# A change to a kernel

A Trainium2 kernel in raw Bass for eight cores. Each change is traced through the code before it is run; then its result is given, and at the end why.

## The inputs

From the reference program:

~~~python
kernel_name = 'mk_seq_preln_d1_jaxref_1024_7ed302'
def setup_inputs(seed: int = 0):
    np.random.seed(seed)
    _w = jnp.asarray
    def _L0_attn_setup():
        import jax, jax.numpy as jnp
        import numpy as np
        H = 16
        LN_EPS = 1e-05
        def _layernorm(x, g, b):
            mu = jnp.mean(x, axis=-1, keepdims=True)
            var = jnp.mean(jnp.square(x - mu), axis=-1, keepdims=True)
            return (x - mu) * jax.lax.rsqrt(var + LN_EPS) * g + b
        key = jax.random.key(seed)
        ks = jax.random.split(key, 4)
        B, T, D = (32, 1024, 1024)
        s = 1.0 / np.sqrt(D)
        return {'x': jax.random.normal(ks[0], (B, T, D), dtype=jnp.float32), 'ln_g': jnp.ones((D,), jnp.float32), 'ln_b': jnp.zeros((D,), jnp.float32), 'Wq': jax.random.normal(ks[1], (D, D), dtype=jnp.float32) * s, 'bq': jnp.zeros((D,), jnp.float32), 'Wk': jax.random.normal(ks[2], (D, D), dtype=jnp.float32) * s, 'bk': jnp.zeros((D,), jnp.float32), 'Wv': jax.random.normal(ks[3], (D, D), dtype=jnp.float32) * s, 'bv': jnp.zeros((D,), jnp.float32)}
    _L0_attn_in = _L0_attn_setup()
    def _L0_ffn_setup():
        import jax, jax.numpy as jnp
        import numpy as np
        DIM = 1024
        HIDDEN = 3072
        SCALE = 1.0 / 127.0
        def _dequant(w_int, dtype):
            return w_int.astype(dtype) * jnp.asarray(SCALE, dtype)
        key = jax.random.key(seed)
        k_x, k_g, k_u, k_d = jax.random.split(key, 4)
        x = jax.random.normal(k_x, (4, 2048, DIM), dtype=jnp.float32)
        w_gate = jax.random.randint(k_g, (HIDDEN, DIM), -127, 128, dtype=jnp.int32)
        w_up = jax.random.randint(k_u, (HIDDEN, DIM), -127, 128, dtype=jnp.int32)
        w_down = jax.random.randint(k_d, (DIM, HIDDEN), -127, 128, dtype=jnp.int32)
        return {'x': x, 'w_gate': w_gate, 'w_up': w_up, 'w_down': w_down}
    _L0_ffn_in = _L0_ffn_setup()
    _d = {
        "L0_attn_x": _L0_attn_in["x"],
        "L0_attn_ln_g": _L0_attn_in["ln_g"],
        "L0_attn_ln_b": _L0_attn_in["ln_b"],
        "L0_attn_Wq": _L0_attn_in["Wq"],
        "L0_attn_bq": _L0_attn_in["bq"],
        "L0_attn_Wk": _L0_attn_in["Wk"],
        "L0_attn_bk": _L0_attn_in["bk"],
        "L0_attn_Wv": _L0_attn_in["Wv"],
        "L0_attn_bv": _L0_attn_in["bv"],
        "L0_ffn_w_gate": _L0_ffn_in["w_gate"],
        "L0_ffn_w_up": _L0_ffn_in["w_up"],
        "L0_ffn_w_down": _L0_ffn_in["w_down"],
    }
    _x0 = _d["L0_attn_x"]
    _d["L0_attn_x"] = jax.random.normal(jax.random.fold_in(jax.random.key(seed), 1), (16, 2048, 1024), dtype=_x0.dtype)
    del _x0
    return _d
~~~

## The kernel

This version passes the check below. Parts that the changes do not touch are left out, as marked.

~~~python
import numpy as np
import concourse.bass as bass
import concourse.mybir as mybir
from concourse.bass_utils import run_bass_kernel_spmd
F32 = mybir.dt.float32
BF16 = mybir.dt.bfloat16
I32 = mybir.dt.int32
AF = mybir.ActivationFunctionType
AX = mybir.AxisListType
OP = mybir.AluOpType
NCORES = 8
T = 2048
D = 1024
HID = 3072
NSEQ = 2
TOK = NSEQ * T
NCH = TOK // 128
CPS = T // 128
NDT = D // 128
NHC = HID // 128
NBLK = TOK // 512
NPAIR = NHC // 2
NSB = TOK // 1024
# ... lines 24 to 30 stand in the diff
BSUM = {1: (11, 22, OP.add), 3: (12, 22, OP.subtract), 4: (21, 11, OP.subtract),
        6: (11, 12, OP.add), 7: (21, 22, OP.add)}
APLAIN = {3: 11, 4: 22}
BPLAIN = {2: 11, 5: 22}
APLACE = {1: 0, 2: 1, 5: 2, 6: 3, 7: 4, 3: 5, 4: 6}
BPLACE = {1: 0, 3: 1, 4: 2, 6: 3, 7: 4, 2: 5, 5: 6}
WBLOCK = {11: 5, 22: 6, 12: 7, 21: 8}
class Prog:
# ... lines 39 to 56 left out
    def op(self, eng, fn, *after, signal=True):
        if not signal:
            self.queue[eng].append((_flat(after), fn, None, 0))
            return None
        h, tok = self._bump(self.SIGNAL[eng], 1)
        self.queue[eng].append((_flat(after), fn, h, 1))
        return tok
    def dma(self, eng, sem, out, in_, *after):
        h, tok = self._bump("d_" + sem, 16)
        self.queue[eng].append((_flat(after), lambda e: e.dma_start(out=out, in_=in_), h, 16))
        return tok
# ... lines 68 to 85 left out
def _flat(tokens):
    out = []
    for t in tokens:
        if t is None:
            continue
        if not isinstance(t, tuple) or not isinstance(t[0], str):
            out.extend(_flat(t))
        else:
            out.append(t)
    return out
class Slots:
    def __init__(self, n):
        self.n = n
        self.free = [[] for _ in range(n)]
def build():
    nc = bass.Bass("TRN2", target_bir_lowering=False)
    def din(name, shape, dt=F32):
        return nc.dram_tensor(name, shape, dt, kind="ExternalInput").ap()
    def scratch(name, shape, dt):
        return nc.dram_tensor(name, shape, dt, kind="Internal").ap()
    x_in = din("x", [TOK, D])
    g_in = din("ln_g", [128, NDT])
    b_in = din("ln_b", [128, NDT])
    w_in = {w: din("W" + w, [NDT, 128, D]) for w in "qkv"}
    bq_in = din("bq", [128, NDT])
    bk_in = din("bk", [D])
    bv_in = din("bv", [D])
    wgu_in = din("wgu", [NPAIR, 2, 128, 4 * 512], I32)
    wd_in = din("wd", [NPAIR, 128, 4 * 512], I32)
    ident_in = din("ident", [128, 128])
    out_hbm = nc.dram_tensor("out", [TOK, D], F32, kind="ExternalOutput").ap()
    s_wgu = scratch("s_wgu", [NPAIR, 2, 128, 7 * 512], BF16)
# ... lines 118 to 124 stand in the diff
    s_m = scratch("s_m", [NSEQ, D], F32)
    arena = nc.alloc_sbuf_tensor("arena", [128, 207 * KB], mybir.dt.uint8)
    base = nc.lookup_mloc(arena).addr
    def A(name, shape, dt, kb):
        return nc.alloc_sbuf_tensor_at(name, shape, dt, offset=base + int(kb * KB)).ap()
    ident = A("ident_f", [128, 128], F32, 0)
    ones = A("ones", [128, 128], F32, 0.5)
    identb = A("ident_b", [128, 128], BF16, 1)
    st = A("st", [128, NCH, 12], F32, 1.25)
    st3 = A("st3", [128, NCH, 6], F32, 2.75)
# ... lines 135 to 144 left out
    x0 = A("x0", [128, 2, D], F32, 16.5)
    t0 = A("t0", [128, D], F32, 24.5)
    hl0 = A("hl0", [128, 2, D], BF16, 28.5)
    kst = A("kst", [128, 2, D], F32, 32.5)
    kmax = A("kmax", [128, NSEQ, D], F32, 40.5)
    ek = A("ek", [128, 2, D], F32, 32.5)
    vs = A("vs", [128, 2, D], F32, 40.5)
    esum = A("esum", [128, D], F32, 48.5)
    qc = A("qc", [128, 2, NDT, 128], F32, 24.5)
    rb = A("rb", [128, D], F32, 32.5)
    yt = A("yt", [128, D], F32, 36.5)
    ty = A("ty", [128, D], F32, 40.5)
    nb = A("nb", [128, 4, 512], F32, 44.5)
    nsum = A("nsum", [128, 2, 512], F32, 116.5)
    npr = A("npr", [128, 2, 2, 512], BF16, 120.5)
    wb = [A(f"wb{i}", [128, 9, 512], BF16, kb) for i, kb in enumerate((160.5, 169.5, 16.5))]
    wsl = [A(f"w{i}", [128, 2, NDT, D], BF16, 52.5 + 32 * i) for i in range(2)]
    stage = A("stage", [128, 2, D], F32, 116.5)
    acc = A("acc", [128, D], F32, 124.5)
    xt = A("xt", [128, 8, 2, NDT, 128], BF16, 128.5)
    x1 = A("x1", [128, 2, D], F32, 160.5)
    wkst = A("wkst", [128, NDT, D], F32, 84.5)
    t1 = A("t1", [128, D], F32, 168.5)
    hl1 = A("hl1", [128, 2, D], BF16, 172.5)
    bk_bc = A("bk_bc", [128, D], F32, 176.5)
    bv_bc = A("bv_bc", [128, D], F32, 180.5)
# ... lines 171 to 189 stand in the diff
    pbb = [pb[6 + v].bitcast(BF16) for v in range(2)]
    P = Prog(nc)
    pfree = [[] for _ in range(8)]
    turn = [0]
    def next_bank():
        i = turn[0] % 4
# ... lines 196 to 200 left out
    def group(pairs, *after, bank=None):
        i = next_bank() if bank is None else bank
        tok = None
        for n, (lhsT, rhs) in enumerate(pairs):
            last = n == len(pairs) - 1
            tok = mm(pb[i], lhsT, rhs, n == 0, last, *((list(after) + pfree[i]) if n == 0 else ()),
                     signal=last)
        return i, tok
    def dve(fn, *after):
        return P.op("vector", fn, *after)
    def act(fn, *after):
        return P.op("scalar", fn, *after)
    def pool(fn, *after):
        return P.op("gpsimd", fn, *after)
    xs = Slots(4)
    xtok = {}
    def load_x(c, i):
        xtok[c] = P.dma("sync", f"x{i}", xbuf(i), x_in[c * 128:(c + 1) * 128, :], xs.free[i])
    load_x(0, 0)
    c_id = P.dma("gpsimd", "c0", ident, ident_in[:, :])
    c_g = P.dma("scalar", "c1", g_col, g_in[:, :])
    c_b = P.dma("scalar", "c2", b_col, b_in[:, :])
# ... lines 223 to 225 left out
    def moments(src, dst, i, *after):
        a = dve(lambda e: e.bn_stats(out=bst[:, i, 0:6], in_=src[:, 0:512]), *after, bfree[i])
        b = dve(lambda e: e.bn_stats(out=bst[:, i, 6:12], in_=src[:, 512:1024]))
# ... lines 229 to 232 left out
    def stats(c, i):
# ... lines 234 to 236 left out
        v = dve(lambda e: e.tensor_scalar(out=s[:, 3:4], in0=s[:, 1:2], scalar1=1.0 + EPS,
                                          scalar2=EPS * EPS, op0=OP.mult, op1=OP.add))
        r = act(lambda e: e.activation(out=s[:, 4:6], in_=s[:, 2:4], func=AF.Sqrt), v)
        q = dve(lambda e: e.reciprocal(out=s[:, 6:8], in_=s[:, 4:6]), r)
        n = dve(lambda e: e.tensor_scalar(out=s[:, 8:10], in0=s[:, 6:8], scalar1=s[:, 0:1],
                                          scalar2=-1.0, op0=OP.mult, op1=OP.mult), q)
        o = dve(lambda e: e.tensor_scalar_add(out=s[:, 10:11], in0=s[:, 6:7], scalar1=1.0))
        return n, o
    tbuf = (t0, t1)
    hlbuf = (hl0, hl1)
    tfree = [[], []]
    hlfree = [[], []]
    def normal(src, scale, shift, j, *after):
# ... lines 250 to 257 stand in the diff
        hl = hlbuf[j]
        out = []
        for v in range(2):
            for k in range(NDT):
                tok = P.op("tensor", lambda e, v=v, k=k: e.transpose(
                    pbb[v][:, k * 128:(k + 1) * 128], hl[:, v, k * 128:(k + 1) * 128], identb),
                    *((ready, c_idb, pfree[6 + v]) if k == 0 else ()), signal=k == NDT - 1)
            flat = dst[:, v].rearrange("p a b -> p (a b)")
            if v == 0:
                m = act(lambda e, flat=flat, v=v: e.copy(flat, pbb[v]), tok, *after)
            else:
                m = dve(lambda e, flat=flat, v=v: e.tensor_copy(out=flat, in_=pbb[v]), tok, *after)
            pfree[6 + v] = [m]
            out.append(m)
        hlfree[j] = [tok]
        return out
    stg = Slots(2)
# ... lines 275 to 277 left out
    def weight_pair(w, slot, k, buf, ld):
        hi = act(lambda e: e.activation(out=wsl[slot][:, 0, k, :], in_=buf, func=AF.Copy,
                                        scale=g_col[:, k:k + 1]), ld, c_g, wfree[slot])
        lo = dve(lambda e: e.scalar_tensor_tensor(out=wsl[slot][:, 1, k, :], in0=buf,
                                                  scalar=g_col[:, k:k + 1], in1=wsl[slot][:, 0, k, :],
                                                  op0=OP.mult, op1=OP.subtract), hi)
        wtok[w].append(lo)
# ... lines 285 to 300 left out
        stg.free[i] = [wtok[w][-1]]
    wsum = {}
    wtok = {w: [] for w in "qkv"}
    def bias_row(w, dst, src, banks=(None, None)):
# ... lines 305 to 324 left out
        pfree[i] = [m]
        accfree = [tok]
        return m
    def project(w, slot, tile, h, *after, bank=None):
        hs = slice(h * 512, (h + 1) * 512)
        pairs = []
        for k in range(NDT):
            for a, b in ((0, 0), (0, 1), (1, 0)):
                pairs.append((tile[:, a, k, :], wsl[slot][:, b, k, hs]))
        return group(pairs, wtok[w][-1], *after, bank=bank)
    wbs = Slots(3)
# ... lines 336 to 339 left out
    NPIECE = 3 * NPAIR
    def piece_load(n):
        i = n % 3
        src = wgu_in[n // 2, n % 2] if n < 2 * NPAIR else wd_in[n - 2 * NPAIR]
        wbl[n] = P.dma("gpsimd", f"wb{i}", wb[i][:, 5:9, :].rearrange("p a b -> p (a b)"), src, wbs.free[i])
    def piece_sum(n):
        buf = wb[n % 3]
        sums, place = (ASUM, APLACE) if n < 2 * NPAIR else (BSUM, BPLACE)
        wbsum[n] = [dve(lambda e, m=m, a=a, b=b, op=op: e.tensor_tensor(
            out=buf[:, place[m], :], in0=buf[:, WBLOCK[a], :], in1=buf[:, WBLOCK[b], :], op=op),
            wbl[n], wbs.free[n % 3]) for m, (a, b, op) in sums.items()]
    def piece_store(n):
        i = n % 3
        if n < 2 * NPAIR:
            t = P.dma("sync", f"wbs{i}", s_wgu[n // 2, n % 2], wb[i][:, 0:7, :].rearrange("p a b -> p (a b)"),
                      wbsum[n])
            wgu_st[n] = t
        else:
            t = P.dma("sync", f"wbs{i}", s_wd[:, :, n - 2 * NPAIR, :].transpose([1, 0, 2]), wb[i][:, 0:7, :],
# ... lines 359 to 371 stand in the diff
    c_bk = None
    def prep_a(c):
        sready[c] = stats(c, c % 4)
    def prep_b(c):
        s = st[:, c, :]
        a, nready[c] = normal(xbuf(c % 4), s[:, 7:8], s[:, 9:10], c % 2, sready[c][0])
        xs.free[c % 4] = [a]
    def prep_c(c):
        i = c % 8
        xready[c] = turned(c % 2, nready[c], xt[:, i], xts.free[i])
        xstore[c] = P.dma("gpsimd", f"xst{i}", s_xT[c],
                          xt[:, i].rearrange("p v a b -> p (v a b)"), xready[c])
    def max_done(s):
        out = []
        for h in range(2):
            i = next_bank()
            for j in range(4):
                k = 4 * h + j
                tok = P.op("tensor", lambda e, i=i, j=j, k=k: e.transpose(
                    pb[i][:, j * 128:(j + 1) * 128], kmax[:, s, k * 128:(k + 1) * 128], ident),
                    *((kmtok[s], c_id, pfree[i]) if j == 0 else ()), signal=j == 3)
            m = dve(lambda e, i=i, h=h: e.tensor_reduce(
                out=mcol[:, s, 4 * h:4 * h + 4], in_=pb[i].rearrange("p (a b) -> p a b", b=128),
                axis=AX.X, op=OP.max), tok)
            pfree[i] = [m]
            out.append(m)
        i = next_bank()
        tr = P.op("tensor", lambda e, i=i: e.transpose(pb[i][0:NDT, 0:128], mcol[:, s, :], ident),
                  out, pfree[i])
        m = dve(lambda e, i=i: e.tensor_copy(out=mrow[:, s, :], in_=pb[i][0:NDT, 0:128]), tr)
        pfree[i] = [m]
        d = P.dma("sync", f"mst{s}", s_m[s].rearrange("(k p) -> k p", p=128), mrow[:, s, :], m)
# ... lines 404 to 446 left out
    for c in range(NCH):
        s, i = divmod(c, CPS)[0], c % 8
        if c + 4 < NCH:
            load_x(c + 4, c % 4)
        if 1 <= c and c + 2 < NCH:
# ... lines 452 to 454 left out
        for h in range(2):
            hs = slice(h * 512, (h + 1) * 512)
            pi, tok = early[c][h] if c in early else project("k", 0, xt[:, i], h, xready[c])
            m = dve(lambda e, pi=pi, hs=hs, c=c: e.tensor_add(
                out=kst[:, c % 2, hs], in0=pb[pi], in1=bk_bc[:, hs]), tok, c_bk, kfree[c % 2])
            pfree[pi] = [m]
            ev.append(m)
            if h == 0 and 2 <= c and c + 1 < NCH:
                prep_c(c + 1)
        xts.free[i] = [tok, xstore[c]]
# ... lines 465 to 470 left out
                out=kmax[:, s, :], in0=kmax[:, s, :], in1=kst[:, c % 2, :]), ev, kmtok[s])
        kstore[c] = P.dma("gpsimd", f"kst{c % 2}", s_k[c * 128:(c + 1) * 128, :], kst[:, c % 2, :], ev)
        kfree[c % 2] = [kstore[c], kmtok[s]]
        if 2 <= c < 2 + NDT:
            weight_tile("v", 1, c - 2)
        if c == 2 + NDT:
# ... lines 477 to 488 stand in the diff
    estok = None
# ... lines 490 to 502 stand in the diff
        a = dve(lambda e: e.tensor_sub(out=kl[:, i, :], in0=kl[:, i, :], in1=m_bc[:, s, :]),
                klk[c], mbc[s])
        b = act(lambda e: e.activation(out=ek[:, j, :], in_=kl[:, i, :], func=AF.Exp), a, ekfree[j])
        kls.free[i] = [b]
        if c % CPS == 0:
# ... lines 508 to 511 left out
    def attend(c):
        s, j = c // CPS, c % 2
        b0 = 4 + 2 * s
        for p in range(NDT):
            tok = mm(pb[b0 + p // 4][:, (p % 4) * 128:(p % 4 + 1) * 128],
                     ek[:, j, p * 128:(p + 1) * 128], vs[:, j, p * 128:(p + 1) * 128],
                     c % CPS == 0 and p % 4 == 0, c % CPS == CPS - 1,
                     *((ekready[c][0], vready[c], pfree[b0], pfree[b0 + 1]) if p == 0 else ()),
# ... lines 520 to 525 left out
    def sums_done(s):
        nonlocal esfree
        i = next_bank()
        for p in range(NDT):
            tok = mm(pb[i][:, p:p + 1], esum[:, p * 128:(p + 1) * 128], ones[:, 0:1], True, True,
                     *((estok, c_ones, pfree[i]) if p == 0 else ()), signal=p == NDT - 1)
        esfree = [tok]
        r = dve(lambda e: e.reciprocal(out=rk[:, s, :], in_=pb[i][:, 0:NDT]), tok)
        pfree[i] = [r]
        rkready[s] = r
    def attend_done(s, last):
# ... lines 537 to 539 left out
        for n in range(2):
            for q in range(2):
                ps = slice(64 * q, 64 * q + 64)
                m = dve(lambda e, n=n, q=q, ps=ps: e.tensor_tensor(
                    out=att[ps, s, 4 * n:4 * n + 4, 64 * q:64 * q + 64],
                    in0=pb[b0 + n][ps, :].rearrange("p (a b) -> p a b", b=128)[:, :, 64 * q:64 * q + 64],
                    in1=rk[ps, s, 4 * n:4 * n + 4].unsqueeze(2).to_broadcast([64, 4, 64]),
                    op=OP.mult), r, last, c_att)
# ... lines 548 to 557 stand in the diff
        wbs.free[i] = kend
    piece_load(0)
    c_bq = None
    for c in range(NCH):
        i = c % 8
        if c + 4 < NCH:
            load_xt(32 + c + 4, c + 4)
        if c + 2 < NCH:
            load_k(c + 2)
        ev = []
        for h in range(2):
            hs = slice(h * 512, (h + 1) * 512)
            pi, tok = project("v", 1, xt[:, i], h, xready[c])
            m = dve(lambda e, pi=pi, hs=hs, c=c: e.tensor_add(
                out=vs[:, c % 2, hs], in0=pb[pi], in1=bv_bc[:, hs]), tok, c_bv, vfree[c % 2])
            pfree[pi] = [m]
            ev.append(m)
            if h == 0 and c > 0:
                attend(c - 1)
            if h == 0 and (c + 1) % CPS == 0:
                sums_done(c // CPS)
            if h == 0 and c + 1 < NCH:
# ... lines 580 to 585 stand in the diff
            c_bq = bias_col("q")
        for n in range(max(c, 2 * c - 28), max(c + 1, 2 * c - 26)):
            if n + 1 < NPIECE:
                piece_load(n + 1)
            piece_sum(n)
# ... lines 591 to 593 left out
    attend(NCH - 1)
    vlast = tok
    klast3 = list(kls.free[0]) + list(kls.free[1]) + list(kls.free[2])
    vend = [vlast, vready[NCH - 1], klast3]
    qstore = {}
    hstore = {}
    qcs = Slots(2)
# ... lines 601 to 604 left out
    nbfree = []
    rbtok = {}
    yparts = {}
    yorder = [8 * b + 4 * h + j for b in range(NSB) for j in range(4) for h in range(2)]
    ystart = [attready[1], ekready[NCH - 1][1], vend, wbs.free]
    ysl = {c: n % 2 for n, c in enumerate(yorder)}
    nstore = {}
    nbtok = {}
    nsfree = [[ystart], [ystart]]
# ... lines 614 to 619 stand in the diff
        xtok[c] = P.dma("sync", f"x{i}", x0[:, i, :], x_in[c * 128:(c + 1) * 128, :], xs.free[i], extra)
        qcl[c] = P.dma("sync", f"qc{i}", qc[:, i], s_qT[:, :, c * 128:(c + 1) * 128].transpose([1, 0, 2]),
                       [qstore[(k, c // 4)] for k in range(NDT)], qcs.free[i], extra)
    def y_base(c):
        nonlocal rbfree
        i = ysl[c]
        rbtok[c] = act(lambda e: e.activation(out=rb, in_=x0[:, i, :], func=AF.Identity,
                                              bias=st[:, c, 8:9], scale=st[:, c, 10:11]),
                       xtok[c], sready[c], rbfree, ystart if c == yorder[0] else [])
        xs.free[i] = [rbtok[c]]
        yparts[c] = []
    def y_part(c, n):
# ... lines 632 to 636 left out
        for j, p in enumerate(heads):
            tok = mm(pb[b][:, j * 130:(j + 1) * 130], qc[:, i, p, :], att[:, s, p, :], j == 0, True,
                     *((qcl[c], attready[s], pfree[b]) if j == 0 else ()), signal=j == m_ - 1)
        r = rq[:, n % 2, 0:2 * m_]
        src = pb[b][:, 0:130 * m_].rearrange("p (a b) -> p a b", b=130)
        a = dve(lambda e: e.reciprocal(out=r.rearrange("p (a b) -> p a b", b=2), in_=src[:, :, 128:130]), tok)
        m = dve(lambda e: e.tensor_tensor(
            out=yt[:, 384 * n:384 * n + 128 * m_].rearrange("p (a l) -> p a l", l=64),
            in0=src[:, :, 0:128].rearrange("p a (h l) -> p a h l", l=64),
            in1=r.rearrange("p (a b) -> p a b", b=2).unsqueeze(3).to_broadcast([128, m_, 2, 64]),
            op=OP.mult), a, ytfree)
        pfree[b] = [m]
        yparts[c].append(m)
# ... lines 650 to 657 left out
    def y_var(c):
        s = st3[:, c, :]
        g = moments(rb, s, ysl[c], ytok[c])
        ytok[c] = dve(lambda e: e.tensor_scalar_add(out=s[:, 2:3], in0=s[:, 1:2], scalar1=EPS), g)
    def y_root(c):
        s = st3[:, c, :]
        hstore[c] = P.dma("sync", "hst", s_h[c * 128:(c + 1) * 128, :], rb, ytok[c])
        ytok[c] = act(lambda e: e.activation(out=s[:, 3:4], in_=s[:, 2:3], func=AF.Sqrt), ytok[c])
    def y_scale(c):
        s = st3[:, c, :]
        q = dve(lambda e: e.reciprocal(out=s[:, 4:5], in_=s[:, 3:4]), ytok[c])
        ytok[c] = dve(lambda e: e.tensor_scalar(out=s[:, 5:6], in0=s[:, 4:5], scalar1=s[:, 0:1],
                                                scalar2=-1.0, op0=OP.mult, op1=OP.mult), q)
    def y_norm(c):
# ... lines 672 to 676 left out
        rbfree = [a, hstore[c]]
    def y_turn(c):
        nonlocal tyfree
        toks = []
        for h in range(2):
            for k in range(4):
                tok = P.op("tensor", lambda e, h=h, k=k: e.transpose(
                    pb[6 + h][:, k * 128:(k + 1) * 128], ty[:, (4 * h + k) * 128:(4 * h + k + 1) * 128], ident),
                    *((ytok[c], c_id, pfree[6 + h]) if k == 0 else ()), signal=k == 3)
            toks.append(tok)
        tyfree = [tok]
        ytok[c] = toks
    def y_blocks(c):
        half = c % 8 // 4
        for h in range(2):
            m = act(lambda e, h=h: e.copy(nb[:, 2 * half + h, :], pb[6 + h]), ytok[c][h], nbfree)
            pfree[6 + h] = [m]
            nbtok[(half, h)] = m
# ... lines 695 to 712 stand in the diff
            if m in BSUM:
                x, y, op = BSUM[m]
                src = nsum[:, i, :]
                ready = dve(lambda e: e.tensor_tensor(out=src, in0=nb[:, nblock[x], :],
# ... lines 717 to 724 stand in the diff
            g = 8 * b + n
            nxt = yorder[g + 1] if g + 1 < NCH else None
            def begin(c=c, nxt=nxt):
                if nxt is not None:
                    y_fetch(nxt)
                y_part(c, 0)
            def norm(c=c, nxt=nxt):
                y_norm(c)
# ... lines 733 to 742 stand in the diff
            self.steps, self.calls, self.done, self.turn = steps, calls, 0, 0
        def __call__(self):
            self.turn += 1
            upto = min(len(self.steps), len(self.steps) * self.turn // self.calls)
            while self.done < upto:
                self.steps[self.done]()
                self.done += 1
    rfree = [[vend], [vend], [], []]
    rld = {}
    def load_ring(n):
        i = n % 4
# ... lines 754 to 770 stand in the diff
        if b == 2:
            y_fetch(yorder[0])
            y_base(yorder[0])
            fill = Steps(y_steps(0), 44)
        s0 = 4 * (b % 2)
        for k in range(NDT):
            es = slice(k * 128, (k + 1) * 128)
            pairs = []
            for d in range(NDT):
                for a, v in ((0, 0), (0, 1), (1, 0)):
                    pairs.append((wsl[0][:, a, d, es], xt[:, s0:s0 + 4, v, d, :]))
            pi, tok = group(pairs, wtok["q"][-1], [xready[4 * b + j] for j in range(4)])
            i = nq % 3
            nq += 1
            m = act(lambda e, pi=pi, i=i, k=k: e.activation(out=qs[:, i, :], in_=pb[pi], func=AF.Exp,
                                                            bias=bq_col[:, k:k + 1]), tok, c_bq, qfree[i])
            pfree[pi] = [m]
            qstore[(k, b)] = P.dma("gpsimd", f"qst{i}", s_qT[k, :, b * 512:(b + 1) * 512], qs[:, i, :], m)
            qfree[i] = [qstore[(k, b)]]
            if fill:
                fill()
        for j in range(4):
            xts.free[s0 + j] = [tok]
        if b + 2 < NBLK:
            load_q_block(b + 2)
# ... lines 796 to 801 stand in the diff
        load_nx(0, n)
    load_ring(2)
# ... lines 804 to 813 stand in the diff
        for m in SEQ:
            r = BANK[m]
            first = r not in bank
            if first:
                bank[r] = bank6[0] % 6
                bank6[0] += 1
            i = bank[r]
            pairs = pairs_of(m)
            for n, (lhsT, rhs) in enumerate(pairs):
                last = n == len(pairs) - 1
                t = mm(pb[i], lhsT, rhs, first and n == 0, last,
                       *((after_of(m), pfree[i] if first else kept[r]) if n == 0 else ()), signal=last)
            tok[m] = t
            if m == 3:
                kept[r] = act(lambda e, i=i: e.copy(s3, pb[i]), t, free)
            elif m == 2:
                kept[r] = act(lambda e, i=i: e.copy(s2, pb[i]), t, free)
                diff = pool(lambda e: e.tensor_sub(out=s3, in0=s3, in1=s2), kept["P"], kept["Q"])
            elif m == 1:
                kept[r] = act(lambda e, i=i: e.copy(s1, pb[i]), t, free)
# ... lines 834 to 839 stand in the diff
                b = dve(lambda e, j=bank["P"]: e.tensor_sub(out=s2, in0=s2, in1=pb[j]), a, tok[5], p_read)
                pfree[bank["P"]] = [p_read, b]
                pfree[i] = [q_read, a]
            elif m == 7:
# ... lines 844 to 928 stand in the diff
                              *after)
                return gtok[q]
            def gated(q, t, src):
                htok[q] = dve(lambda e: e.scalar_tensor_tensor(
                    out=hf[:, q, :], in0=src, scalar=QS, in1=gt[q], op0=OP.mult, op1=OP.mult),
                    t, gtok[q], hffree[q])
                gtfree[q] = [htok[q]]
# ... lines 936 to 990 stand in the diff
        last = []
        def write(q, t, src, j=j):
# ... lines 993 to 1019 stand in the diff
    with nc.Block() as block:
        P.emit(block)
    return nc
_NC_CACHE = {}
def kernel(**inputs):
# ... lines 1025 to 1032 left out
    def cols(v):
        return np.ascontiguousarray(v.reshape(NDT, 128).T)
    def wt(name):
        return np.ascontiguousarray(arr(name).T).reshape(NDT, 128, D)
    def blocks(w):
        w = w.reshape(2, NPAIR, 128, 2, 4, 128).transpose(0, 3, 1, 5, 4, 2)
        return np.stack([w[0, 0], w[1, 1], w[0, 1], w[1, 0]], axis=2)
    gu = np.stack([blocks(arr("L0_ffn_w_gate", np.int32)), blocks(arr("L0_ffn_w_up", np.int32))], axis=1)
    wd = arr("L0_ffn_w_down", np.int32).T.reshape(2, NPAIR, 128, 2, 512)
# ... lines 1042 to 1063 left out
~~~

## The check

Each version is built for the chip and then run in the instruction-level simulator with its race detector on. The run must end, and the outputs must be finite and agree with the reference within bounds. A version can fail by a data race, a semaphore race, a deadlock, NaN or inf, wrong values, a read of memory that it has not written, or a refusal by the build. The simulator fills memory that was never written with NaN and refuses most reads of bytes that still belong to an earlier tile.

## Change 1, to the kernel above

~~~diff
--- before.py
+++ after.py
@@ -24,7 +24,7 @@
 EPS = 1e-5
 QS = 1.0 / 127.0
 KB = 1024
-SEQ = (3, 2, 1, 5, 4, 7, 6)
+SEQ = (3, 2, 6, 1, 5, 4, 7)
 BANK = {3: "P", 2: "Q", 1: "R", 5: "P", 4: "Q", 7: "R", 6: "T"}
 ASUM = {1: (11, 22, OP.add), 2: (21, 22, OP.add), 5: (11, 12, OP.add),
         6: (21, 11, OP.subtract), 7: (12, 22, OP.subtract)}
@@ -118,7 +118,7 @@
     s_wd = scratch("s_wd", [7, 128, NPAIR, 512], BF16)
     s_xT = scratch("s_xT", [NCH, 128, 2 * D], BF16)
     s_n = scratch("s_n", [NSB, 7, 4, 128, D], BF16)
-    s_g = scratch("s_g", [NCH // 2, 7, 128, NPAIR, 256], BF16)
+    s_g = scratch("s_g", [NCH // 2, 4, 128, NPAIR, 128], F32)
     s_k = scratch("s_k", [TOK, D], F32)
     s_qT = scratch("s_qT", [NDT, 128, TOK], F32)
     s_h = scratch("s_h", [TOK, D], F32)
@@ -171,19 +171,20 @@
     m_bc = A("m_bc", [128, NSEQ, D], F32, 184.5)
     kl = A("kl", [128, 3, D], F32, 192.5)
     qs = A("qs", [128, 3, 512], F32, 192.5)
-    nx = [A(f"nx{i}", [128, 4, 2, 4, 128], BF16, 160.5 + 8 * i if i < 4 else 84.5 + 8 * (i - 4))
-          for i in range(7)]
+    nx = [A(f"nx{i}", [128, 4, 2, 4, 128], BF16, kb) for i, kb in
+          enumerate((160.5, 168.5, 176.5, 184.5, 84.5, 92.5, 100.5, 66.5, 74.5, 128.5))]
     ring = [A(f"ring{i}", [128, 7, 4, 128], BF16, kb) for i, kb in enumerate((108.5, 198.5, 52.5, 59.5))]
-    hf = A("hf", [128, 9, 512], F32, 66.5)
-    ho = A("ho", [128, 7, 4, 2, 128], BF16, 128.5)
-    ps = A("ps", [128, 2, 3, 512], F32, 142.5)
-    gt = [A(f"gt{i}", [128, 512], F32, kb) for i, kb in enumerate((124.5, 126.5, 154.5, 156.5))]
+    hf = A("hf", [128, 4, 512], F32, 136.5)
+    ps = A("ps", [128, 2, 3, 512], F32, 144.5)
+    gt = [A(f"gt{i}", [128, 512], F32, kb) for i, kb in enumerate((124.5, 126.5, 156.5, 158.5))]
+    hb = A("hb", [128, 4, NPAIR, 128], F32, 16.5)
+    hsum = [A(f"hsum{i}", [128, NPAIR, 128], F32, kb) for i, kb in enumerate((192.5, 198.5))]
+    hring = [A(f"hr{i}", [128, NPAIR, 2, 128], BF16, kb)
+             for i, kb in enumerate((8, 116.5, 128.5, 74.5, 160.5, 108.5, 66.5))]
     wdn = [A(f"wdn{i}", [128, NPAIR, 512], BF16, kb)
-           for i, kb in enumerate((16.5, 28.5, 40.5, 160.5, 172.5, 84.5, 96.5))]
-    hring = [A(f"hr{i}", [128, NPAIR, 2, 128], BF16, kb)
-             for i, kb in enumerate((108.5, 198.5, 116.5, 52.5, 58.5, 64.5, 70.5))]
-    h1 = [A(f"h1{i}", [128, 2, D], F32, kb) for i, kb in enumerate((184.5, 76.5))]
-    ost = A("ost", [128, 4, 512], F32, 128.5)
+           for i, kb in enumerate((40.5, 168.5, 180.5, 84.5, 96.5, 52.5, 136.5))]
+    h1 = [A(f"h1{i}", [128, D], F32, kb) for i, kb in enumerate((80.5, 124.5))]
+    ost = [A(f"ost{i}", [128, 512], F32, kb) for i, kb in enumerate((134.5, 166.5, 156.5, 158.5))]
     def xbuf(i):
         return x0[:, i, :] if i < 2 else x1[:, i - 2, :]
     pb = [nc.alloc_psum_tensor(f"pb{i}", [128, 512], F32).ap() for i in range(8)]
@@ -250,8 +251,8 @@
         t, hl = tbuf[j], hlbuf[j]
         a = act(lambda e: e.activation(out=t, in_=src, func=AF.Identity, bias=shift, scale=scale),
                 *after, tfree[j])
-        b = dve(lambda e: e.tensor_copy(out=hl[:, 0], in_=t), a, hlfree[j])
-        d = dve(lambda e: e.tensor_sub(out=hl[:, 1], in0=t, in1=hl[:, 0]), b)
+        b = act(lambda e: e.copy(hl[:, 0], t), a, hlfree[j])
+        d = dve(lambda e: e.tensor_sub(out=hl[:, 1], in0=t, in1=hl[:, 0]), b, hlfree[j])
         tfree[j] = [d]
         return a, d
     def turned(j, ready, dst, *after):
@@ -359,13 +360,22 @@
                       wbsum[n])
             wd_st[n - 2 * NPAIR] = t
         wbs.free[i] = [t]
-    sready = {}
-    nready = {}
     xts = Slots(8)
     xstore = {}
     xready = {}
+    kls = Slots(3)
+    klk = {}
+    kstore = {}
+    def load_k(c):
+        i = c % 3
+        klk[c] = P.dma("sync", f"kl{i}", kl[:, i, :], s_k[c * 128:(c + 1) * 128, :], kstore[c], kls.free[i])
+    def load_xt(n, c):
+        i = n % 8
+        xready[c] = [P.dma("sync", f"xl{i}", xt[:, i].rearrange("p v a b -> p (v a b)"), s_xT[c],
+                           xstore[c], xts.free[i])]
+    sready = {}
+    nready = {}
     kfree = [[], []]
-    kstore = {}
     mready = {}
     mbc = {}
     kmtok = {}
@@ -477,12 +487,12 @@
             c_bv = bias_row("v", bv_bc, bv_in)
         if c == CPS + 1:
             max_done(0)
+        if c >= NCH - 4:
+            load_xt(32 + c - NCH + 4, c - NCH + 4)
+    load_k(0)
+    load_k(1)
     max_done(1)
     wfree[0] = [klast]
-    kls = Slots(3)
-    for i in range(3):
-        kls.free[i] = []
-    klk = {}
     ekfree = [[kstore[NCH - 2], kstore[NCH - 1]], [kstore[NCH - 2], kstore[NCH - 1]]]
     vfree = [[mready[0], mready[1]], [mready[0], mready[1]]]
     esfree = []
@@ -490,13 +500,6 @@
     ekready = {}
     vready = {}
     attready = {}
-    def load_k(c):
-        i = c % 3
-        klk[c] = P.dma("sync", f"kl{i}", kl[:, i, :], s_k[c * 128:(c + 1) * 128, :], kstore[c], kls.free[i])
-    def load_xt(n, c):
-        i = n % 8
-        xready[c] = [P.dma("sync", f"xl{i}", xt[:, i].rearrange("p v a b -> p (v a b)"), s_xT[c],
-                           xstore[c], xts.free[i])]
     def exps(c):
         nonlocal estok, esfree
         s, i, j = c // CPS, c % 3, c % 2
@@ -548,10 +551,6 @@
                 out.append(m)
             pfree[b0 + n] = [out[-2], out[-1]]
         attready[s] = out
-    for c in range(4):
-        load_xt(32 + c, c)
-    for c in range(2):
-        load_k(c)
     exps(0)
     kend = [klast, kfree[0], kfree[1], tfree, hlfree, ev, xs.free]
     for i in range(3):
@@ -580,6 +579,8 @@
                 exps(c + 1)
         vready[c] = ev
         xts.free[i] = [tok]
+        if c >= NCH - 4:
+            load_xt(64 + c - NCH + 4, c - NCH + 4)
         if 1 <= c <= NDT:
             weight_tile("q", 0, c - 1)
         if c == NDT + 1:
@@ -614,6 +615,7 @@
     npfree = [[ystart], [ystart]]
     nmade = {}
     nlow = {}
+    nhigh = {}
     def y_fetch(c):
         i = ysl[c]
         extra = ystart if c in yorder[:2] else []
@@ -695,18 +697,21 @@
     nblock = {11: 0, 21: 1, 12: 2, 22: 3}
     def y_product(b, j, n):
         nonlocal nbfree
-        if n > 1:
+        if n > 2:
+            nstore[(b, n - 3, j)] = P.dma("sync", f"npr{(n - 3) % 2}", s_n[b, n - 3, j],
+                                          npr[:, (n - 3) % 2].rearrange("p v t -> p (v t)"), nlow[n - 3])
+            npfree[(n - 3) % 2] = [nstore[(b, n - 3, j)]]
+        if 1 < n < 9:
             k = n - 2
-            nstore[(b, k, j)] = P.dma("sync", f"npr{k % 2}", s_n[b, k, j],
-                                      npr[:, k % 2].rearrange("p v t -> p (v t)"), nlow[k])
-            npfree[k % 2] = [nstore[(b, k, j)]]
+            whole, ready = nmade[k]
+            nlow[k] = dve(lambda e: e.tensor_sub(out=npr[:, k % 2, 1, :], in0=whole, in1=npr[:, k % 2, 0, :]),
+                          nhigh[k], ready, npfree[k % 2])
+            nsfree[k % 2] = [nlow[k], nhigh[k]]
+            nbfree = [nlow[k], nhigh[k]]
         if 0 < n < 8:
-            k = n - 1
-            whole, hi, ready = nmade[k]
-            nlow[k] = dve(lambda e: e.tensor_sub(out=npr[:, k % 2, 1, :], in0=whole, in1=npr[:, k % 2, 0, :]),
-                          hi, ready, npfree[k % 2])
-            nsfree[k % 2] = [nlow[k], hi]
-            nbfree = [nlow[k], hi]
+            h = (n - 1) % 2
+            part, made = nmade[n - 1]
+            nhigh[n - 1] = act(lambda e: e.copy(npr[:, h, 0, :], part), made, npfree[h])
         if n < 7:
             m, i = SEQ[n], n % 2
             ready = list(nbtok.values())
@@ -717,8 +722,7 @@
                                                       in1=nb[:, nblock[y], :], op=op), ready, nsfree[i])
             else:
                 src = nb[:, nblock[BPLAIN[m]], :]
-            hi = act(lambda e: e.copy(npr[:, i, 0, :], src), ready, npfree[i])
-            nmade[n] = (src, hi, ready)
+            nmade[n] = (src, ready)
     def y_steps(b):
         out = []
         for n, c in enumerate(yorder[8 * b:8 * b + 8]):
@@ -733,10 +737,10 @@
                 if nxt is not None:
                     y_base(nxt)
             out += [begin, lambda c=c: y_part(c, 1), lambda c=c: y_part(c, 2), lambda c=c: y_sum(c),
-                    lambda c=c: y_var(c), lambda c=c: y_root(c), lambda c=c: y_scale(c), norm,
+                    lambda: None, lambda c=c: y_var(c), lambda c=c: y_root(c), lambda c=c: y_scale(c), norm,
                     lambda c=c: y_turn(c), lambda c=c: y_blocks(c)]
             if n % 2 == 1:
-                out += [lambda j=n // 2, m=m: y_product(b, j, m) for m in range(9)]
+                out += [lambda j=n // 2, m=m: y_product(b, j, m) for m in range(10)]
         return out
     class Steps:
         def __init__(self, steps, calls):
@@ -754,17 +758,17 @@
         k = n % (2 * NPAIR)
         rld[n] = P.dma("sync", f"ring{i}", ring[i].rearrange("p m a b -> p (m a b)"), s_wgu[k // 2, k % 2],
                        wgu_st[k], rfree[i])
-    nxfree = [[vend, wbs.free] for _ in range(7)]
+    nxfree = [[vend, wbs.free] for _ in range(7)] + [[], [], []]
     nxld = {}
     def load_nx(b, n):
-        nxld[(b, n)] = P.dma("sync", f"nx{n}", nx[n].rearrange("p j v a t -> p j (v a t)"),
-                             s_n[b, n].transpose([1, 0, 2]), [nstore[(b, n, j)] for j in range(4)], nxfree[n])
+        i = (7 * b + n) % 10
+        nxld[(b, n)] = P.dma("sync", f"nx{i}", nx[i].rearrange("p j v a t -> p j (v a t)"),
+                             s_n[b, n].transpose([1, 0, 2]), [nstore[(b, n, j)] for j in range(4)], nxfree[i])
     qfree = [[klast3] for _ in range(3)]
     nq = 0
     def load_q_block(b):
         for j in range(4):
             load_xt(64 + 4 * b + j, 4 * b + j)
-    load_q_block(0)
     load_q_block(1)
     fill = None
     for b in range(NBLK):
@@ -796,6 +800,8 @@
     qlast = tok
     rfree[2] = [qlast]
     rfree[3] = [qlast]
+    for i in range(7, 10):
+        nxfree[i] = [qlast]
     load_ring(0)
     load_ring(1)
     for n in range(7):
@@ -804,10 +810,7 @@
     load_ring(3)
     bank6 = [0]
     psfree = [[qlast, qfree], [qlast, qfree]]
-    nset = [0]
-    def strassen(pairs_of, after_of, use12, use21, use11, use22, step):
-        k = nset[0] % 2
-        nset[0] += 1
+    def strassen(k, pairs_of, after_of, use12, use21, use11, use22, step):
         s3, s2, s1 = ps[:, k, 0, :], ps[:, k, 1, :], ps[:, k, 2, :]
         free = psfree[k]
         bank, tok, kept = {}, {}, {}
@@ -834,6 +837,9 @@
                 both = pool(lambda e: e.tensor_add(out=s1, in0=s1, in1=s3), kept["R"], diff)
             elif m == 5:
                 p_read = use12(i, t)
+                c = dve(lambda e, i=bank["T"]: e.tensor_add(out=s1, in0=pb[i], in1=s1), tok[6], both)
+                pfree[bank["T"]] = [c]
+                u22 = use22(s1, c)
             elif m == 4:
                 a = dve(lambda e, i=i: e.tensor_add(out=s2, in0=pb[i], in1=s3), t, diff)
                 q_read = use21(i, [t, a])
@@ -844,85 +850,81 @@
                 c = dve(lambda e, i=i: e.tensor_add(out=s2, in0=pb[i], in1=s2), t, b)
                 pfree[i] = [c]
                 u11 = use11(s2, c)
-            else:
-                c = dve(lambda e, i=i: e.tensor_add(out=s1, in0=pb[i], in1=s1), t, both)
-                pfree[i] = [c]
-                u22 = use22(s1, c)
             step(m, t)
         psfree[k] = [u11, u22, a, both]
     hblock = {11: 0, 12: 1, 21: 2, 22: 3}
-    def hidden_sums(b, p, htok):
-        made, low = {}, {}
-        reads = {q: [] for q in range(4)}
-        def total(k):
-            m = SEQ[k]
-            if m in ASUM:
-                x, y, op = ASUM[m]
-                x, y = hblock[x], hblock[y]
-                q = 4 + list(ASUM).index(m)
-                ready = pool(lambda e: e.tensor_tensor(out=hf[:, q, :], in0=hf[:, x, :], in1=hf[:, y, :],
-                                                       op=op), htok[x], htok[y], hffree[q])
-                reads[x].append(ready)
-                reads[y].append(ready)
-            else:
-                q = hblock[APLAIN[m]]
-                ready = htok[q]
-            made[k] = (q, hf[:, q, :].rearrange("p (j t) -> p j t", t=128), ready)
-        def high(k):
-            q, src, ready = made[k]
-            low[k] = act(lambda e: e.copy(ho[:, k, :, 0, :], src), ready, hofree[k])
-        def rest(k):
-            q, src, ready = made[k]
-            lo = dve(lambda e: e.tensor_sub(out=ho[:, k, :, 1, :], in0=src, in1=ho[:, k, :, 0, :]),
-                     low[k], ready, hofree[k])
-            low[k] = lo
-            if q >= 4:
-                hffree[q] = [lo]
-            else:
-                reads[q].append(lo)
-                hffree[q] = reads[q]
-        def store(k):
-            gstore[(b, p, k)] = P.dma("sync", f"ho{k}", s_g[4 * b:4 * b + 4, k, :, p, :].transpose([1, 0, 2]),
-                                      ho[:, k].rearrange("p j v t -> p j (v t)"), low[k])
-            hofree[k] = [gstore[(b, p, k)]]
-        def step(i):
-            for k, f in ((i - 3, store), (i - 2, rest), (i - 1, high), (i, total)):
-                if 0 <= k < 7:
-                    f(k)
-            if i == 9:
-                for q in range(4):
-                    hffree[q] = reads[q]
-        return [lambda: None] + [lambda i=i: step(i) for i in range(10)]
     pending = []
-    hffree = [[] for _ in range(9)]
-    hofree = [[] for _ in range(7)]
+    hffree = [[] for _ in range(4)]
     gtfree = [[qfree], [qfree], [qfree], [qfree]]
     gstore = {}
     lastmm = [None]
+    def store_hidden(b, p, q, tok):
+        gstore[(b, q)] = P.dma("sync", f"hf{q}", s_g[4 * b:4 * b + 4, q, :, p, :].transpose([1, 0, 2]),
+                               hf[:, q, :].rearrange("p (j t) -> p j t", t=128), tok)
+        hffree[q] = [gstore[(b, q)]]
     wdl = {}
-    hld = {}
+    hbl = {}
+    hbfree = [[] for _ in range(4)]
+    hsfree = [[], []]
     hrfree = [[] for _ in range(7)]
+    hready = {}
+    hmade = {}
+    NHS = 7 * (NCH // 2)
+    hlast = {11: 4, 21: 2, 12: 6, 22: 6}
     def load_down(n, *after):
         wdl[n] = P.dma("sync", f"wdn{n}", wdn[n].rearrange("p a b -> p (a b)"),
                        s_wd[BPLACE[SEQ[n]]].rearrange("p a b -> p (a b)"), list(wd_st.values()), *after)
-    def load_hr(n):
+    def load_hb(j, x):
+        q = hblock[x]
+        hbl[(j, x)] = P.dma("sync", f"hb{q}", hb[:, q].rearrange("p a t -> p (a t)"),
+                            s_g[j, q].rearrange("p a t -> p (a t)"), gstore[(j // 4, q)], hbfree[q])
+    def hidden_total(n):
         j, k = divmod(n, 7)
-        hld[n] = P.dma("sync", f"hr{n % 7}", hring[n % 7].rearrange("p a v t -> p (a v t)"),
-                       s_g[j, k].rearrange("p a b -> p (a b)"),
-                       [gstore[(j // 4, p, k)] for p in range(NPAIR)], hrfree[n % 7])
+        m = SEQ[k]
+        if m in ASUM:
+            x, y, op = ASUM[m]
+            src = hsum[n % 2]
+            ready = dve(lambda e: e.tensor_tensor(out=src, in0=hb[:, hblock[x]], in1=hb[:, hblock[y]], op=op),
+                        hbl[(j, x)], hbl[(j, y)], hsfree[n % 2])
+            used = (x, y)
+        else:
+            x = APLAIN[m]
+            src = hb[:, hblock[x]]
+            ready = hbl[(j, x)]
+            used = (x,)
+        hi = act(lambda e: e.copy(hring[n % 7][:, :, 0, :], src), ready, hrfree[n % 7])
+        hmade[n] = (src, ready, hi, used)
+    def hidden_rest(n):
+        j, k = divmod(n, 7)
+        src, ready, hi, used = hmade[n]
+        lo = dve(lambda e: e.tensor_sub(out=hring[n % 7][:, :, 1, :], in0=src, in1=hring[n % 7][:, :, 0, :]),
+                 hi, ready, hrfree[n % 7])
+        hready[n] = lo
+        if SEQ[k] in ASUM:
+            hsfree[n % 2] = [lo]
+        for x in hblock:
+            if x in used:
+                hbfree[hblock[x]] = [lo, ready, hi]
+            if hlast[x] == k and j + 1 < NCH // 2:
+                load_hb(j + 1, x)
     for b in range(NSB):
         fill = Steps(y_steps(b + 1), 150) if b + 1 < NSB else None
         if b == NSB - 1:
             yend = [nsfree, npfree, nbfree, tyfree, ytfree, rbfree, qcs.free, xs.free]
-            for n in range(3):
-                load_down(n, yend)
-            hrfree[2] = yend
+            for q in range(4):
+                hbfree[q] = yend
+            for i, x in ((0, 8), (1, None), (2, 9), (3, 8), (4, 0)):
+                hrfree[i] = [yend, [] if x is None else nxfree[x]]
+            hsfree[0] = [qfree]
+            for x in hblock:
+                load_hb(0, x)
+            load_down(0, yend)
         for p in range(NPAIR):
             n = (b * NPAIR + p) * 2
             gtok = {}
             htok = {}
             def operands(n):
-                return lambda m: [(ring[n % 4][:, APLACE[m], k, :], nx[SEQ.index(m)][:, :, v, k, :])
+                return lambda m, b=b: [(ring[n % 4][:, APLACE[m], k, :], nx[(7 * b + SEQ.index(m)) % 10][:, :, v, k, :])
                                   for k in range(4) for v in range(2)]
             def silu(q, t, src, *after):
                 gtok[q] = act(lambda e: e.activation(out=gt[q], in_=src, func=AF.Silu, scale=QS), t, gtfree[q],
@@ -936,55 +938,53 @@
                 return htok[q]
             def step(m, t):
                 lastmm[0] = t
-                if pending:
+                while pending and m != 7:
                     pending.pop(0)()
                 if fill:
                     fill()
+                k = SEQ.index(m)
                 if p == NPAIR - 1 and step.u == 1:
-                    nxfree[SEQ.index(m)] = [t]
-                    if b + 1 < NSB:
-                        load_nx(b + 1, SEQ.index(m))
+                    nxfree[(7 * b + k) % 10] = [t]
+                    if 3 <= k + 3 < 7 and b + 1 < NSB:
+                        load_nx(b + 1, k + 3)
+                    if b == NSB - 1 and k in (1, 2, 4, 5):
+                        load_down({1: 1, 2: 2, 4: 3, 5: 4}[k], nxfree[(7 * b + k - 1) % 10],
+                                  nxfree[(7 * b + k) % 10])
+                if p == NPAIR - 2 and step.u == 1 and k < 3 and b + 1 < NSB:
+                    load_nx(b + 1, k)
+                if b == NSB - 1 and step.u == 1 and p >= NPAIR - 5 and k in (2, 5):
+                    n = p - (NPAIR - 5)
+                    (hidden_total if k == 2 else hidden_rest)(n)
             for u, use in enumerate((silu, gated)):
                 step.u = u
-                strassen(operands(n + u), lambda m, n=n + u: (rld[n], nxld[(b, SEQ.index(m))]),
+                strassen(u, operands(n + u), lambda m, n=n + u: (rld[n], nxld[(b, SEQ.index(m))]),
                          lambda i, t: use(2, t, pb[i]), lambda i, t: use(1, t, pb[i]),
                          lambda src, t: use(0, t, src), lambda src, t: use(3, t, src), step)
                 rfree[(n + u) % 4] = [lastmm[0]]
                 if n + u + 4 < 2 * NPAIR * NSB:
                     load_ring(n + u + 4)
-            pending.extend(hidden_sums(b, p, htok))
+            for q in (2, 3, 1, 0):
+                pending.append(lambda b=b, p=p, q=q, tok=htok[q]: store_hidden(b, p, q, tok))
     while pending:
         pending.pop(0)()
-    hend = [lastmm[0], hffree, hofree, gtfree, psfree]
-    hrfree[0] = [rfree[0]]
-    hrfree[1] = [rfree[1]]
-    for i in range(3, 7):
-        hrfree[i] = hend
-    h1s = Slots(2)
-    h1s.free = [hend, hend]
+    hend = [lastmm[0], hffree, gtfree, psfree]
+    hrfree[5] = [rfree[0]]
+    hsfree[1] = [rfree[1]]
+    hrfree[6] = [nxfree[7]]
+    h1free = [[hend, nxfree[8]], [hend]]
     h1ld = {}
-    ofree = [hend, hend, hend, hend]
+    ofree = [hend, [hend, nxfree[0]], hend, hend]
     outs = []
     def load_h1(j):
-        i = j % 2
         for h in range(2):
             c = 8 * (j // 4) + 4 * h + j % 4
-            h1ld[(j, h)] = P.dma("sync", f"h1{i}{h}", h1[i][:, h, :], s_h[c * 128:(c + 1) * 128, :],
-                                 hstore[c], h1s.free[i])
-    for n in range(3):
-        load_hr(n)
-    load_down(3, hend)
-    load_hr(3)
-    load_down(4, hend)
-    load_hr(4)
+            h1ld[(j, h)] = P.dma("sync", f"h1{h}", h1[h], s_h[c * 128:(c + 1) * 128, :], hstore[c], h1free[h])
     load_down(5, hend)
-    load_hr(5)
     load_down(6, hend)
-    load_hr(6)
     load_h1(0)
-    load_h1(1)
+    hidden_total(5)
     def store_out(q, c, ws, m):
-        o = P.dma("sync", f"out{q}", out_hbm[c * 128:(c + 1) * 128, ws], ost[:, q, :], m)
+        o = P.dma("sync", f"out{q}", out_hbm[c * 128:(c + 1) * 128, ws], ost[q], m)
         ofree[q] = [o]
         outs.append(o)
     for j in range(NCH // 2):
@@ -993,27 +993,29 @@
             h, w = q // 2, q % 2
             c = 8 * (j // 4) + 4 * h + j % 4
             ws = slice(w * 512, (w + 1) * 512)
-            m = dve(lambda e: e.scalar_tensor_tensor(out=ost[:, q, :], in0=src, scalar=QS,
-                                                     in1=h1[j % 2][:, h, ws], op0=OP.mult, op1=OP.add),
-                    t, h1ld[(j, h)], ofree[q])
+            m = dve(lambda e: e.scalar_tensor_tensor(out=ost[q], in0=src, scalar=QS, in1=h1[h][:, ws],
+                                                     op0=OP.mult, op1=OP.add), t, h1ld[(j, h)], ofree[q])
             pending.append(lambda: store_out(q, c, ws, m))
             last.append(m)
             return m
         def step(m, t, j=j):
             n = 7 * j + SEQ.index(m)
             hrfree[n % 7] = [t]
-            if n + 7 < 7 * (NCH // 2):
-                load_hr(n + 7)
-            while pending and m in (3, 7, 6):
+            while pending and m in (3, 4):
                 pending.pop(0)()
-        strassen(lambda m, j=j: [(hring[SEQ.index(m)][:, p, v, :], wdn[SEQ.index(m)][:, p, :])
-                                 for p in range(NPAIR) for v in range(2)],
-                 lambda m, j=j: (hld[7 * j + SEQ.index(m)], wdl[SEQ.index(m)]),
+            if n + 6 < NHS:
+                hidden_total(n + 6)
+            if n + 5 < NHS:
+                hidden_rest(n + 5)
+        strassen(1, lambda m, j=j: [(hring[SEQ.index(m)][:, p, v, :], wdn[SEQ.index(m)][:, p, :])
+                                    for p in range(NPAIR) for v in range(2)],
+                 lambda m, j=j: (hready[7 * j + SEQ.index(m)], wdl[SEQ.index(m)]),
                  lambda i, t: write(1, t, pb[i]), lambda i, t: write(2, t, pb[i]),
                  lambda src, t: write(0, t, src), lambda src, t: write(3, t, src), step)
-        h1s.free[j % 2] = last
-        if j + 2 < NCH // 2:
-            load_h1(j + 2)
+        for h in range(2):
+            h1free[h] = last
+        if j + 1 < NCH // 2:
+            load_h1(j + 1)
     while pending:
         pending.pop(0)()
     P.op("sync", lambda e: e.nop(), outs, signal=False)
~~~

### Trace

1. Hunks in order:
- `SEQ` becomes (3, 2, 6, 1, 5, 4, 7).
- `s_g` becomes four F32 blocks per j.
- SBUF layout: ten `nx`, smaller `hf`, `ps` moved, new `hb` (16.5) and `hsum` (192.5, 198.5), moved `hring`, `wdn`, `h1`, `ost`.
- `normal`: the high copy moves to ScalarE.
- `load_k`, `load_xt` and their dictionaries are hoisted; xt loads are issued at the ends of the K and V loops.
- `y_product` gains a stage (10 steps); `y_steps` gains an empty step.
- `load_nx` rotates over ten slots; `nxfree` has ten entries.
- `strassen` takes k; the C22 sum moves to m == 5.
- `hidden_sums` is replaced by `store_hidden`, `load_hb`, `hidden_total` and `hidden_rest`.
- The last superblock starts hidden sums and down-weight loads early; the down loop is rewired.

2. `normal`: `b = act(... e.copy(hl[:, 0], t), a, hlfree[j])` waits on the producer of t, and `d` waits on b and `hlfree[j]`. `tfree = [d]` covers the copy, because d follows b. It closes.

3. xt loads. At K trip c = 28, `load_xt(32, 0)` targets slot 0, whose `xts.free[0]` was set at c = 24; c = 31 targets slot 3, set at c = 27. V trips 28 to 31 repeat this with n = 64 to 67. Chunks 28 to 31 live in slots 4 to 7. Q block 0 then reads slots 0 to 3 through `xready[0..3]`. It closes.

4. `y_product`. At n = 3 the store reads npr[0] after `nlow[0]`; then the low of k = 1 goes to npr[1]; then the high of 2 goes to npr[0] after `npfree[0]`, which is that store. At n = 9 only the store of 6 runs. The total of n reuses nsum[n % 2] after the low and high of n - 2. All seven stores exist. It closes.

5. Are the stores recorded when `load_nx(b + 1, k)` asks for them? One superblock has 8·11 + 4·10 = 128 steps over 150 calls. At p = 10, u = 1, k = 0 the turn is 148, so 128·148 // 150 = 126 steps are done. The store of (n = 0, j = 3) is step index 121. k = 1 and k = 2 need 122 and 123. At p = 11 all 128 are done. It closes.

6. nx slots: b = 0 uses 0..6, b = 1 uses 7, 8, 9, 0..3, b = 2 uses 4..9, 0, b = 3 uses 1..7. `load_nx(b+1, k+3)` targets (7b + k) % 10, just set to `[t]`. `load_nx(1, 0..2)` targets 7, 8, 9, guarded by `qlast`, which covers wsl[0] and xt. It closes.

7. `strassen`: bank R holds products 1 and 7, P holds 3 and 5, Q holds 2 and 4, T holds 6. Product 7 adds with `first` false after `kept["R"]`. At m == 5, `c` adds pb[T] to s1 after `tok[6]` and `both`, giving P6 + P1 + P3 - P2, which is C22. C11 comes from s2 and is not touched. `psfree[k]` still holds u11, u22, a and both. It closes.

8. Hidden stores: `gstore[(b, q)]` is the token of the last p on one chained semaphore, since each gated write waits on `hffree[q]`, the previous store. A load that waits on it sees all twelve pieces. The Trainium skill says the full increment means the data has landed. It closes.

9. `hlast` under the new SEQ: the A operands are k0: 11; k1: 21, 22; k2: 21, 11; k3: 11, 22; k4: 11, 12; k5: 22; k6: 12, 22. Last uses are 11 at 4, 21 at 2, 12 and 22 at 6, as the table says. `hbl[(j+1, 22)]` is made by rest(j, 6), before total(j+1, 1). It closes.

10. Down weights in b = 3: wdn1 168.5–180.5 lies on nx1 and nx2, and is issued at k = 1 with slots 1 and 2. wdn2 takes slots 2 and 3, wdn3 slots 4 and 5, wdn4 slots 5 and 6. wdn0 40.5–52.5 covers `ty` and `nb` and waits on `yend`. wdn5 (rings 2 and 3) and wdn6 (hf and ps[0]) wait on `hend`. They close.

11. `hring`: hr2, hr3 and hr4 lie on nx9, nx8 and nx0, last used in b = 2 and guarded by `hrfree`. hr0 and hr1 wait on `yend`. hr5 lies on ring0 and hr6 on nx7; both are first written after the FFN loop, with `rfree[0]` and `nxfree[7]`. They close as far as printed lines show; the small tensors near 8 KB are left out.

12. `hsum`: each holds 12·128·4 = 6144 bytes. hsum[0] is 192.5–198.5, on qs, guarded by `hsfree[0] = [qfree]`. hsum[1] is 198.5–204.5. Ring slot 1 is `ring1` at 198.5 with 7·4·128·2 = 7168 bytes, so 198.5–205.5. Who keeps hsum[1] off a live ring1? `hsfree = [hsfree...]` starts as `hsfree = [[], []]`, and `hsfree[1] = [rfree[1]]` runs only after the whole `for b` loop.

13. First use of hsum[1]. In b = 3, p >= 7, u = 1: `n = p - (NPAIR - 5)`, with `hidden_total` at k == 2. At p = 7, n = 0 and m = 3 is plain, so no hsum. At p = 8, n = 1, and SEQ[1] = 2 is in ASUM, so `src = hsum[n % 2]` is hsum[1]. Its VectorE write waits on `hbl[(0, 21)]`, `hbl[(0, 22)]` and `hsfree[1]`, which is empty.

14. Ring use at that point: the piece index is (3·12 + 8)·2 + 1 = 89, and 89 % 4 = 1. So ring[1] is the operand being read by this very strassen: `ring[n % 4][:, APLACE[m], k, :]`. The step runs after m = 6 (k = 2); products 1, 5, 4 and 7 still read APLACE 0, 2, 6 and 4 of ring1. The write covers bytes 0 to 6143 of the ring tile; one block is 1024 bytes, so it spans blocks 0 to 5, including those of products 1, 5 and 7.

15. Could an earlier VectorE instruction supply the order? The VectorE instructions queued before it wait at most on products already traced for this strassen, and none waits on products 1, 5, 4 or 7 of piece 89. The next VectorE waits on those products come later in the queue. Nor does the PE wait on this write before products 1 and 5 read. The Trainium skill's overview says the engines run in parallel and synchronize only through semaphores, so the write and those reads are unordered. The write also lands in bytes that later products need.

16. It repeats at p = 10: n = 3, m = 1 is in ASUM, again hsum[1]. Piece 93 is in ring1 and being read. `hsfree[1]` is then the low of n = 1, which says nothing of the ring. The late `hsfree[1] = [rfree[1]]` guards only later sums.

17. Remaining: h1 and `ost` lie on nx8, gt0 and gt1, nx9, nx0, gt2 and gt3, and wait on `hend` (with `gtfree`), plus `nxfree[8]` for h1[0] and `nxfree[0]` for ost[1]. hf 136.5–144.5 is written only after FFN products, later on the PE than the xt reads. No cycle shows on the sync queue: each store or load waits on work traced before it.

18. Weighing: the hsum[1] write over live ring1 exists on every schedule, with no token between it and the PE reads of products 1 and 5 of piece 89. Wrong values would follow from the same overlap, but the race detector meets the unordered pair first. The forecast is a data race in SBUF during superblock 3, pair 8.

Verdict before the run: it fails with a data race (chance of passing: 3 in 100).

### Result

The version read memory that it had not written, or went out of bounds.

~~~text
RuntimeError: Attempt to read data for sbuf tensor ring1_101 (id: 65) accessed memory that's potentially conflicting with
  - hsum1_112 (line 129, 
~~~

## Trying a fix

Steps 12 to 16 found this: the message's `ring1_101` is the live operand and `hsum1_112` the conflicting tile; the rest is cut. Sums 1 and 3 need storage off `ring1`. `hsum[0]` serves, since each rest precedes the next total; waiting for `rfree[1]` would lose the early start.

~~~diff
--- before.py
+++ after.py
@@ -884,7 +884,7 @@
         if m in ASUM:
             x, y, op = ASUM[m]
-            src = hsum[n % 2]
+            src = hsum[n % 2 if n > 4 else 0]
             ready = dve(lambda e: e.tensor_tensor(out=src, in0=hb[:, hblock[x]], in1=hb[:, hblock[y]], op=op),
-                        hbl[(j, x)], hbl[(j, y)], hsfree[n % 2])
+                        hbl[(j, x)], hbl[(j, y)], hsfree[n % 2 if n > 4 else 0])
             used = (x, y)
         else:
@@ -902,5 +902,5 @@
         hready[n] = lo
         if SEQ[k] in ASUM:
-            hsfree[n % 2] = [lo]
+            hsfree[n % 2 if n > 4 else 0] = [lo]
         for x in hblock:
             if x in used:
~~~

Sums 1 to 4 now share `hsum[0]`, each waiting through `hsfree[0]` for the previous low part, which itself follows the high copy. `hsum[1]` is first written for sum 9, after `rfree[1]`. No space or semaphore is added. The remaining risk is a second fault hidden by the first, perhaps where `hr0` covers small tensors whose lines are left out; the printed guards make a pass likely. Chance of passing: 84 in 100.

The patched version passed the check.

The run confirms that the refused read is gone and that no second fault shows; the patched version was not run on a chip. The patch cures the fault: early sums leave `ring1` alone. It gives up alternation for those sums, though each rest already preceded the next total on VectorE. The forecast's "each waiting through `hsfree[0]` for the previous low part" is false for sum 1, which waits for `qfree`. The note on `hr0` was a guess at left-out lines.

## Why change 1 failed

The deciding rule comes from the check's statement: most reads of bytes that still belong to an earlier tile are refused; here the refused read through `ring1` met `hsum1`. Before the change, the hidden sums were made in `hf` and `ho`, at other addresses than any `ring` slot, so making a sum wrote no ring bytes; the loads into `hring` slots that lie on a `ring` slot waited for `rfree` or `hend`. A chip could be harmed too: the Trainium skill's architecture page says that engines synchronize only through semaphores, and the sums could replace up-projection weights that the matmuls still need.

The trace in hindsight. Steps 12 to 16 found the real cause. Step 18 chose the wrong class: "the race detector meets the unordered pair first". That was assumed. The check also refuses most reads of bytes that still belong to an earlier tile, and `ring` and `hsum` are separate tensors sharing bytes. Which check speaks first was not settled by the printed code, so a data race and a refused read should have been weighed together.

Step 14 is too narrow in "The step runs after m = 6". That is trace order only. `hidden_total` takes no product token, so products 3, 2 and 6 of piece 89, at `APLACE` 5, 1 and 3, are exposed as well. Step 12 also quotes `hsfree = [hsfree...]`, which the code does not contain; the line is `hsfree = [[], []]`. The trace named no separate second fault, and the repeat in step 16 is gone in the patched version too.

To carry over. When work on an overlaid buffer is moved ahead of the end of a loop, check that its first early use is ordered, by a free token assigned in time or by another wait, after every use, read or write, of the old contents of those bytes, whichever tensor names them. If the overlap is between two differently named tensors, weigh a refused read as well as a race.
